# A change to a kernel

A Trainium2 kernel in Tile for eight cores. Each change is traced through the code before it is run; then its result is given, and at the end why.

## The inputs

From the reference program:

~~~python
kernel_name = 'mk_metaformer_d2_conv_nhwc128_02ee6d'
~~~

The reference program's inputs, by name, type and shape, before any split over the cores:

~~~text
x: bfloat16 [1, 256, 256, 128]
L0_conv_ln_scale: bfloat16 [128]
L0_conv_ln_bias: bfloat16 [128]
L0_conv_Wq: bfloat16 [128, 128]
L0_conv_Wk: bfloat16 [128, 128]
L0_conv_Wv: bfloat16 [128, 128]
L0_conv_Wb: bfloat16 [128, 4]
L0_conv_Wg: bfloat16 [128, 128]
L0_conv_Wo: bfloat16 [128, 128]
L0_ffn_W: bfloat16 [128, 128]
L0_ffn_V: bfloat16 [128, 128]
L0_ffn_gamma: bfloat16 [128]
L0_ffn_beta: bfloat16 [128]
L1_conv_ln_w: bfloat16 [128]
L1_conv_ln_b: bfloat16 [128]
L1_conv_W1: bfloat16 [256, 256]
L1_conv_b1: bfloat16 [256]
L1_conv_W2: bfloat16 [64, 64]
L1_conv_b2: bfloat16 [64]
L1_conv_W3: bfloat16 [4, 4]
L1_conv_b3: bfloat16 [4]
L1_conv_We: bfloat16 [128, 128]
L1_conv_be: bfloat16 [128]
L1_ffn_router_w: bfloat16 [128, 8]
L1_ffn_router_b: bfloat16 [8]
L1_ffn_expert_w: bfloat16 [8, 128, 128]
L1_ffn_expert_b: bfloat16 [8, 128]
~~~

## The kernel

This version passes the check below.

~~~python
from contextlib import ExitStack
from concourse import mybir
import concourse.bass as bass
from concourse.replica_groups import get_cc_xor_peer_info
import numpy as np
F32 = mybir.dt.float32
F16 = mybir.dt.float16
BF = mybir.dt.bfloat16
I32 = mybir.dt.int32
AF = mybir.ActivationFunctionType
OP = mybir.AluOpType
AX = mybir.AxisListType
GRP = [list(range(8))]
FTHR = 0.0
VMAX = 3900.0
CS = 15.8
KW = 8
CL = 16
NCH = 512
NCHS = 512
def input_shard_spec():
    return {"x": (None, ("core_a", "core_b", "hbm"), None, None)}
def _consts():
    g = np.arange(256)
    ah, aw = g // 16, g % 16
    r2 = np.zeros((64, 256), np.float32)
    r2[(ah // 2) * 8 + aw // 2, g] = 1
    k2 = (ah % 2) * 2 + aw % 2
    m2 = (k2[:, None] == k2[None, :]).astype(np.float32)
    r3 = np.zeros((4, 256), np.float32)
    r3[(ah // 8) * 2 + aw // 8, g] = 1
    k3 = (ah % 8) * 8 + aw % 8
    m3 = (k3[:, None] == k3[None, :]).astype(np.float32)
    sel = np.zeros((8, 16), np.float32)
    for r in range(8):
        if r > 0:
            sel[r, r - 1] = 1
            sel[r, 8] = 1
    return r2, m2, r3, m3, sel
class Ker:
    def __init__(self, tc, ins, outs, flag):
        self.tc, self.nc, self.ins, self.out, self.flag = tc, tc.nc, ins, outs[0], flag
        r2n, m2n, r3n, m3n, seln = _consts()
        it = self.nc.inline_tensor
        self.consts = [it(a, name=n) for a, n in ((r2n, "c_r2"), (m2n, "c_m2"), (r3n, "c_r3"), (m3n, "c_m3"), (seln, "c_sel"))]
    def rsqrt(self, pool, v, n, tag):
        nc = self.nc
        yi = pool.tile([128, n], I32, name=tag + "yi")
        nc.vector.tensor_scalar(out=yi[:], in0=v.bitcast(I32), scalar1=1, scalar2=None, op0=OP.logical_shift_right)
        nc.vector.tensor_scalar(out=yi[:], in0=yi[:], scalar1=-1, scalar2=0x5F3759DF, op0=OP.mult, op1=OP.add)
        y = yi[:].bitcast(F32)
        t = pool.tile([128, n], F32, name=tag + "t")
        r = pool.tile([128, n], F32, name=tag + "r")
        for it in range(2):
            nc.vector.tensor_tensor(out=t[:], in0=y, in1=y, op=OP.mult)
            nc.vector.tensor_tensor(out=t[:], in0=t[:], in1=v, op=OP.mult)
            nc.vector.tensor_scalar(out=t[:], in0=t[:], scalar1=-0.5, scalar2=1.5, op0=OP.mult, op1=OP.add)
            nc.vector.tensor_tensor(out=r[:], in0=t[:], in1=y, op=OP.mult)
            y = r[:]
        return r
    def ln_stats(self, pool, src, n, mul, eps, tag):
        nc = self.nc
        st = pool.tile([128, n, 6], F32, name=tag + "st")
        for t in range(n):
            nc.vector.bn_stats(out=st[:, t, :], in_=src[t])
        mean = pool.tile([128, n], F32, name=tag + "mean")
        var = pool.tile([128, n], F32, name=tag + "var")
        d = pool.tile([128, n], F32, name=tag + "d")
        nb = pool.tile([128, n], F32, name=tag + "nb")
        nc.gpsimd.tensor_tensor(out=mean[:], in0=st[:, :, 1], in1=st[:, :, 4], op=OP.add)
        nc.gpsimd.tensor_tensor(out=d[:], in0=st[:, :, 1], in1=st[:, :, 4], op=OP.subtract)
        nc.vector.tensor_tensor(out=var[:], in0=st[:, :, 2], in1=st[:, :, 5], op=OP.add)
        nc.gpsimd.tensor_tensor(out=d[:], in0=d[:], in1=d[:], op=OP.mult)
        nc.vector.tensor_scalar(out=var[:], in0=var[:], scalar1=mul / 128.0, scalar2=eps, op0=OP.mult, op1=OP.add)
        nc.vector.tensor_scalar(out=d[:], in0=d[:], scalar1=0.25 * mul, scalar2=None, op0=OP.mult)
        nc.vector.tensor_tensor(out=var[:], in0=var[:], in1=d[:], op=OP.add)
        nc.gpsimd.tensor_scalar(out=mean[:], in0=mean[:], scalar1=0.5, scalar2=None, op0=OP.mult)
        r = self.rsqrt(pool, var[:], n, tag)
        nc.vector.tensor_tensor(out=nb[:], in0=mean[:], in1=r[:], op=OP.mult)
        nc.vector.tensor_scalar(out=nb[:], in0=nb[:], scalar1=-1.0, scalar2=None, op0=OP.mult)
        return mean, r, nb
    def norm(self, eng, out, in_, mean, r, nb, t):
        nc = self.nc
        if eng in "vp":
            (nc.vector if eng == "v" else nc.gpsimd).tensor_scalar(out=out, in0=in_, scalar1=mean[:, t : t + 1], scalar2=r[:, t : t + 1], op0=OP.subtract, op1=OP.mult)
        else:
            nc.scalar.activation(out=out, in_=in_, func=AF.Identity, scale=r[:, t : t + 1], bias=nb[:, t : t + 1])
    def evac(self, k, out, in_):
        if k % 2 == 0:
            self.nc.vector.tensor_copy(out=out, in_=in_)
        else:
            self.nc.scalar.activation(out=out, in_=in_, func=AF.Copy)
    def run(self, safe):
        tc, nc, ins = self.tc, self.nc, self.ins
        mm = nc.tensor.matmul
        V, S, P = nc.vector, nc.scalar, nc.gpsimd
        d_r2, d_m2, d_r3, d_m3, d_sel = self.consts
        sfx = "_safe" if safe else ""
        pid = nc.sync.partition_id()
        with tc.sbuf_pool(name="cst" + sfx, bufs=1) as cp, tc.sbuf_pool(name="wk" + sfx, bufs=2) as wk, tc.sbuf_pool(name="big" + sfx, bufs=1) as bg:
            stk = ExitStack()
            pp = stk.enter_context(tc.psum_pool(name="ps" + sfx, bufs=2))
            psM = lambda dt=F32, n=512: pp.tile([128, n], dt, name="o", tag="o")
            psO = psM
            psT = lambda dt=F16, n=1024: pp.tile([128, n], dt, name="m", tag="m", bufs=1)
            psG = lambda: pp.tile([128, 512], F32, name="gr", tag="gram", bufs=1)
            psS = lambda: pp.tile([128, 1024], F32, name="s", tag="s")
            x = bg.tile([128, 32, 2, 128], BF, name="x", tag="X")
            xd = ins["x"][0].rearrange("i (p e) c -> p i e c", e=2)
            for g in range(4):
                nc.sync.dma_start(out=x[:, g * 8 : g * 8 + 8], in_=xd[:, g * 8 : g * 8 + 8])
            def load(nm, shape, view=None):
                t = cp.tile(shape, BF, name="ld_" + nm)
                nc.scalar.dma_start(out=t[:], in_=view if view is not None else ins[nm][:, :])
                return t
            def col(nm, n=128):
                t = cp.tile([n, 1], BF, name="ldc_" + nm)
                nc.scalar.dma_start(out=t[:], in_=ins[nm][:].rearrange("(c o) -> c o", o=1))
                f = cp.tile([n, 1], F32, name="ldf_" + nm)
                P.tensor_copy(out=f[:], in_=t[:])
                return t, f
            Wq, Wk, Wv, Wg, Wo = (load("L0_conv_" + n, [128, 128]) for n in ("Wq", "Wk", "Wv", "Wg", "Wo"))
            Wb = load("L0_conv_Wb", [128, 4])
            _, ls = col("L0_conv_ln_scale")
            lb, _ = col("L0_conv_ln_bias")
            Wf = load("L0_ffn_W", [128, 128])
            Vf = load("L0_ffn_V", [128, 128])
            _, gam = col("L0_ffn_gamma")
            _, bet = col("L0_ffn_beta")
            idf = cp.tile([128, 128], F32, name="idf")
            P.memset(idf[:], 1.0)
            P.affine_select(out=idf[:], in_=idf[:], pattern=[[-1, 128]], compare_op=OP.is_equal, fill=0.0, base=0, channel_multiplier=1)
            idh = cp.tile([128, 128], F16, name="idh")
            idb = cp.tile([128, 128], BF, name="idb")
            V.tensor_copy(out=idh[:], in_=idf[:])
            V.tensor_copy(out=idb[:], in_=idf[:])
            ones32 = cp.tile([128, 32], BF, name="ones32")
            P.memset(ones32[:], 2.0**-41)
            ncs = cp.tile([128, 1], F32, name="ncs")
            P.memset(ncs[:], -CS)
            oneh = cp.tile([128, 128], F16, name="oneh")
            P.memset(oneh[:], 1.0)
            onef = cp.tile([128, 1], F32, name="onef")
            P.memset(onef[:], 1.0)
            sc = 1.0 / 32**0.5
            wq, wk_, wg = (cp.tile([128, 128], F16, name="h" + n) for n in ("wq", "wk", "wg"))
            wvb = cp.tile([128, 132], F16, name="hwvb")
            wv, wb = wvb[:, 0:128], wvb[:, 128:132]
            V.tensor_scalar(out=wq[:], in0=Wq[:], scalar1=ls[:], scalar2=sc, op0=OP.mult, op1=OP.mult)
            for a, b_ in ((wk_[:], Wk), (wv, Wv), (wg[:], Wg), (wb, Wb)):
                V.tensor_scalar(out=a, in0=b_[:], scalar1=ls[:], scalar2=None, op0=OP.mult)
            wo = cp.tile([128, 128], BF, name="hwo")
            V.tensor_scalar(out=wo[:], in0=Wo[:], scalar1=2.0**-41, scalar2=None, op0=OP.mult)
            pq = psM()
            mm(pq[:, 0:1], lhsT=Wq[:], rhs=lb[:], start=True, stop=True)
            mm(pq[:, 1:2], lhsT=Wg[:], rhs=lb[:], start=True, stop=True)
            qb = cp.tile([128, 1], F32, name="qb")
            gb = cp.tile([128, 1], F32, name="gb")
            V.tensor_scalar(out=qb[:], in0=pq[:, 0:1], scalar1=sc, scalar2=None, op0=OP.mult)
            V.tensor_copy(out=gb[:], in_=pq[:, 1:2])
            mm(pq[:, 2:3], lhsT=Wv[:], rhs=lb[:], start=True, stop=True)
            vbc = cp.tile([128, 1], F32, name="vbc")
            V.tensor_copy(out=vbc[:], in_=pq[:, 2:3])
            wov = cp.tile([128, 128], F16, name="hwov")
            V.tensor_scalar(out=wov[:], in0=Wo[:], scalar1=vbc[:], scalar2=None, op0=OP.mult)
            znT = bg.tile([128, 64, 128], F16, name="znT", tag="A")
            qT = bg.tile([128, 32, 256], F16, name="qT", tag="B")
            kT = bg.tile([128, 32, 256], F16, name="kT", tag="C")
            tg = bg.tile([128, 32, 256], F16, name="tg", tag="E")
            vt = bg.tile([128, 64, 128], F16, name="vt", tag="D")
            bsend = bg.tile([128, 4, 2, 32], F16, name="bsend")
            for g in range(4):
                zn = wk.tile([128, 16, 128], F16, name="zn", tag="lnA")
                src = [x[:, g * 8 + t // 2, t % 2, :] for t in range(16)]
                mean, r, nb = self.ln_stats(wk, src, 16, 1 + 1e-5, 1e-11, "ln")
                for t in range(16):
                    self.norm("v" if t % 2 else "a", zn[:, t, :], src[t], mean, r, nb, t)
                for h in range(2):
                    pt = psM(F16, 1024)
                    for t in range(8):
                        nc.tensor.transpose(pt[:, t * 128 : t * 128 + 128], zn[:, h * 8 + t, :], idh[:])
                    t0 = g * 16 + h * 8
                    self.evac(h, znT[:, t0 : t0 + 8, :], pt[:].rearrange("p (t c) -> p t c", t=8))
                for h in range(4):
                    t0 = g * 16 + h * 4
                    pt = psS()
                    for t in range(4):
                        c0 = (t // 2) * 512 + (t % 2) * 132
                        mm(pt[:, c0 : c0 + 132], lhsT=znT[:, t0 + t, :], rhs=wvb[:], start=True, stop=True)
                    pt4 = pt[:].rearrange("p (a f) -> p a f", a=2)[:, :, 0:264].rearrange("p a (b c) -> p a b c", b=2)
                    self.evac(h, vt[:, t0 : t0 + 4, :].rearrange("p (a b) c -> p a b c", a=2), pt4[:, :, :, 0:128])
                    self.evac(h + 1, bsend[:].rearrange("p h e i -> p i e h")[:, t0 // 2 : t0 // 2 + 2], pt4[:, :, :, 128:132])
            brecv = wk.tile([128, 8, 256], F16, name="brecv", tag="srecv", bufs=1)
            with tc.collective(replica_groups=GRP, shared_outs=[brecv[:]], sems=1) as cc:
                inc = cc.remote_dma_broadcast_einops(brecv[:], bsend[:].rearrange("p h e i -> p (h e i)"), remote_sem=cc.sems[0], repeat="R p f -> S p R f")
                cc.wait_inc(cc.sems[0], inc, acquire=[brecv[:]])
            bT = bg.tile([128, 4, 2, 256], F16, name="bT", tag="bT")
            for h in range(4):
                for ej in range(2):
                    V.tensor_copy(
                        out=bT[:, h, :, ej * 128 : ej * 128 + 128].rearrange("p e (R m) -> p R e m", R=8),
                        in_=brecv[:].rearrange("p R (h e m f) -> p R h e m f", h=4, e=2, m=16)[:, :, h, :, :, ej],
                    )
            znf = znT[:].rearrange("p t c -> p (t c)")
            gsigs = []
            for n in range(16):
                c0 = slice(n * 512, n * 512 + 512)
                pt = psS()
                mm(pt[:, 0:512], lhsT=wq[:], rhs=znf[:, c0], start=True, stop=True)
                mm(pt[:, 512:1024], lhsT=wk_[:], rhs=znf[:, c0], start=True, stop=True)
                V.tensor_scalar(out=qT[:].rearrange("p i j -> p (i j)")[:, c0], in0=pt[:, 0:512], scalar1=qb[:], scalar2=None, op0=OP.add)
                self.evac(n, kT[:].rearrange("p i j -> p (i j)")[:, c0], pt[:, 512:1024])
                pg = psM()
                mm(pg[:], lhsT=wg[:], rhs=znf[:, c0], start=True, stop=True)
                gsig = S.activation(out=tg[:].rearrange("p i j -> p (i j)")[:, c0], in_=pg[:], func=AF.Sigmoid, bias=gb[:])
                gsigs.append(gsig)
            x1 = bg.tile([128, 64, 128], F16, name="x1", tag="F")
            xt = bg.tile([128, CL, NCH + 1], F16, name="xt", tag="G")
            gram = psG()
            nosync = mybir.DependencyInfo(mybir.DependencyClass.NoSync, mybir.DependencyReason.DATA)
            pl_ = S.preload_act_table_set("natural_log_exp_and_others")
            for sg in gsigs:
                tc.add_manual_dep(pl_.ins, sg.ins.name, nosync, reason="table order")
            pes, pos = {}, {}
            acc = cp.tile([128, 64], F32, name="acc")
            def scores(i, hp):
                ps = psS()
                for h2 in range(2):
                    mm(ps[:, h2 * 512 : h2 * 512 + 512], lhsT=idh[:], rhs=bT[:, hp * 2 + h2].rearrange("p e j -> p (e j)"), start=True, stop=True)
                for kt in range(2):
                    for h2 in range(2):
                        h = hp * 2 + h2
                        c0 = h2 * 512 + kt * 256
                        mm(ps[:, c0 : c0 + 256], lhsT=kT[32 * h : 32 * h + 32, i, kt * 128 : kt * 128 + 128], rhs=qT[32 * h : 32 * h + 32, i, :], start=False, stop=True, skip_group_check=True)
                pe = pes[i, hp] = wk.tile([128, 2, 2, 256], BF, name="pe", tag="pe", bufs=4)
                ex = S.activation(out=pe[:].rearrange("p a b c -> p (a b c)"), in_=ps[:], func=AF.Exp, bias=ncs[:], accum_out=acc[:, i * 2 + hp : i * 2 + hp + 1])
                tc.add_manual_dep(ex.ins, pl_.ins.name, nosync, reason="table order")
            def values(i):
                pe = [pes.pop((i, 0)), pes.pop((i, 1))]
                po = pos[i] = psO()
                for kt in range(2):
                    for h in range(4):
                        mm(po[32 * h : 32 * h + 32, 0:256], lhsT=vt[:, i * 2 + kt, 32 * h : 32 * h + 32], rhs=pe[h // 2][:, h % 2, kt, :], start=(kt == 0), stop=(kt == 1), skip_group_check=True)
                for kt in range(2):
                    for h in range(4):
                        mm(po[32 * h : 32 * h + 32, 256:512], lhsT=ones32[:], rhs=pe[h // 2][:, h % 2, kt, :], start=(kt == 0), stop=(kt == 1), skip_group_check=True)
            def finish_row(i):
                po = pos.pop(i)
                a = wk.tile([128, 256], F32, name="att")
                V.tensor_scalar(out=a[:], in0=po[:, 256:512], scalar1=2.0**63, scalar2=2.0**-63, op0=OP.min, op1=OP.max)
                S.activation(out=a[:], in_=a[:], func=AF.Ln)
                S.activation(out=a[:], in_=a[:], func=AF.Exp, scale=-1.0)
                V.tensor_tensor(out=a[:], in0=po[:, 0:256], in1=a[:], op=OP.mult)
                o = wk.tile([128, 256], BF, name="oT")
                P.tensor_tensor(out=o[:], in0=tg[:, i, :], in1=a[:], op=OP.mult)
                return po, o
            def project(i, po, o):
                for e in range(2):
                    ce = slice(e * 128, e * 128 + 128)
                    mm(po[:, ce], lhsT=tg[:, i, ce], rhs=wov[:], start=True, stop=False)
                    mm(po[:, ce], lhsT=o[:, ce], rhs=wo[:], start=False, stop=True)
                V.tensor_tensor(out=x1[:, i * 2 : i * 2 + 2, :], in0=po[:, 0:256].rearrange("p (e c) -> p e c", e=2), in1=x[:, i], op=OP.add)
            def ln2(i0):
                st = wk.tile([128, 8, 6], F32, name="l2st")
                for t in range(8):
                    V.bn_stats(out=st[:, t, :], in_=x1[:, i0 * 2 + t, :])
                mean, var, d = (wk.tile([128, 8], F32, name="l2" + n_) for n_ in ("mean", "var", "d"))
                P.tensor_tensor(out=mean[:], in0=st[:, :, 1], in1=st[:, :, 4], op=OP.add)
                P.tensor_tensor(out=d[:], in0=st[:, :, 1], in1=st[:, :, 4], op=OP.subtract)
                P.tensor_tensor(out=var[:], in0=st[:, :, 2], in1=st[:, :, 5], op=OP.add)
                P.tensor_tensor(out=d[:], in0=d[:], in1=d[:], op=OP.mult)
                P.tensor_scalar(out=mean[:], in0=mean[:], scalar1=0.5, scalar2=None, op0=OP.mult)
                P.tensor_scalar(out=d[:], in0=d[:], scalar1=32.0, scalar2=128.0 * 1e-5, op0=OP.mult, op1=OP.add)
                P.tensor_tensor(out=var[:], in0=var[:], in1=d[:], op=OP.add)
                S.activation(out=var[:], in_=var[:], func=AF.Ln, scale=1.0 / 128)
                S.activation(out=var[:], in_=var[:], func=AF.Exp, scale=-0.5)
                xn = wk.tile([128, 8, 129], F16, name="xn", tag="xn", bufs=2)
                P.memset(xn[:, :, 128:129], 1.0)
                for t in range(8):
                    eng = V if t % 2 else P
                    eng.tensor_scalar(out=xn[:, t, 0:128], in0=x1[:, i0 * 2 + t, :], scalar1=mean[:, t : t + 1], scalar2=var[:, t : t + 1], op0=OP.subtract, op1=OP.mult)
                return xn
            def tr2(i0, xn):
                pt = psT()
                for t in range(8):
                    tt = i0 * 2 + t
                    nc.tensor.transpose(pt[:, t * 128 : t * 128 + 128], xn[:, t, 0:128], idh[:])
                    mm(gram[:, 0:129], lhsT=xn[:, t, 0:128], rhs=xn[:, t, :], start=(tt == 0), stop=(tt == 63), skip_group_check=True)
                for k in range(4):
                    ii = i0 + k
                    V.tensor_copy(
                        out=xt[:, :, 1 + ii * 16 : 17 + ii * 16].rearrange("p (m e) q -> p e q m", e=2),
                        in_=pt[:, k * 256 : k * 256 + 256].rearrange("p (e q m) -> p e q m", e=2, q=16),
                    )
            wof = cp.tile([128, 128], F16, name="hwof") if safe else None
            if safe:
                V.tensor_copy(out=wof[:], in_=Wo[:])
            def safe_row(i):
                po = psO()
                for jt in range(2):
                    cj = slice(jt * 128, jt * 128 + 128)
                    for h in range(4):
                        ps = psS()
                        for kt in range(2):
                            mm(ps[:, kt * 128 : kt * 128 + 128], lhsT=bT[:, h, kt, cj], rhs=idh[:], start=True, stop=True)
                        mm(ps[:, 512:768], lhsT=qT[32 * h : 32 * h + 32, i, cj], rhs=kT[32 * h : 32 * h + 32, i, :], start=True, stop=True)
                        sb = wk.tile([128, 256], F32, name="att")
                        V.tensor_copy(out=sb[:], in_=ps[:, 0:256])
                        V.tensor_tensor(out=sb[:], in0=sb[:], in1=ps[:, 512:768], op=OP.add)
                        m = wk.tile([128, 1], F32, name="smax")
                        V.tensor_reduce(out=m[:], in_=sb[:], axis=AX.X, op=OP.max)
                        V.tensor_scalar(out=sb[:], in0=sb[:], scalar1=m[:], scalar2=None, op0=OP.subtract)
                        S.activation(out=sb[:], in_=sb[:], func=AF.Exp)
                        V.tensor_reduce(out=m[:], in_=sb[:], axis=AX.X, op=OP.add)
                        V.reciprocal(out=m[:], in_=m[:])
                        pn = wk.tile([128, 256], F16, name="oT")
                        V.tensor_scalar(out=pn[:], in0=sb[:], scalar1=m[:], scalar2=None, op0=OP.mult)
                        pt = psT()
                        for kt in range(2):
                            nc.tensor.transpose(pt[:, kt * 128 : kt * 128 + 128], pn[:, kt * 128 : kt * 128 + 128], idh[:])
                        pe = wk.tile([128, 2, 128], F16, name="pe", tag="pe", bufs=4)
                        V.tensor_copy(out=pe[:].rearrange("p a c -> p (a c)"), in_=pt[:, 0:256])
                        for kt in range(2):
                            mm(po[32 * h : 32 * h + 32, cj], lhsT=vt[:, i * 2 + kt, 32 * h : 32 * h + 32], rhs=pe[:, kt, :], start=(kt == 0), stop=(kt == 1), skip_group_check=True)
                o = wk.tile([128, 256], F16, name="oT")
                V.tensor_tensor(out=o[:], in0=po[:, 0:256], in1=tg[:, i, :], op=OP.mult)
                px = psO()
                for e in range(2):
                    ce = slice(e * 128, e * 128 + 128)
                    mm(px[:, ce], lhsT=tg[:, i, ce], rhs=wov[:], start=True, stop=False)
                    mm(px[:, ce], lhsT=o[:, ce], rhs=wof[:], start=False, stop=True)
                V.tensor_tensor(out=x1[:, i * 2 : i * 2 + 2, :], in0=px[:, 0:256].rearrange("p (e c) -> p e c", e=2), in1=x[:, i], op=OP.add)
            if safe:
                for i in range(32):
                    safe_row(i)
                    if i % 4 == 3:
                        tr2(i - 3, ln2(i - 3))
            fin, lns = {}, {}
            for u in range(0 if safe else 64 + 16):
                i, kt = u // 2, u % 2
                if i < 32:
                    scores(i, kt)
                if kt == 1 and 1 <= i < 33:
                    values(i - 1)
                if kt == 1 and 0 <= i - 1 < 32:
                    fin[i - 1] = finish_row(i - 1)
                if kt == 0 and 0 <= i - 3 < 32:
                    project(i - 3, *fin.pop(i - 3))
                    if (i - 3) % 4 == 3:
                        lns[i - 6] = ln2(i - 6)
                if kt == 1 and (i - 8) in lns:
                    tr2(i - 8, lns.pop(i - 8))
            assert not lns and not fin
            NS = 129 + KW // 2
            ssend = wk.tile([128, NS], F32, name="ssend", bufs=1)
            V.tensor_copy(out=ssend[:, 0:129], in_=gram[:, 0:129])
            V.tensor_copy(out=ssend[:, 129:NS].bitcast(F16), in_=xt[:, CL - KW : CL, NCH])
            srecv = wk.tile([128, 8, NS], F32, name="srecv", tag="srecv", bufs=1)
            with tc.collective(replica_groups=GRP, shared_outs=[srecv[:]], sems=1) as cc:
                inc = cc.remote_dma_broadcast_einops(srecv[:], ssend[:], remote_sem=cc.sems[0], repeat="R p f -> S p R f")
                cc.wait_inc(cc.sems[0], inc, acquire=[srecv[:]])
            sel = cp.tile([128, 16], F32, name="sel")
            nc.sync.dma_start(out=sel[:], in_=d_sel[bass.ds(pid, 1), :].broadcast_to([128, 16]))
            hm = wk.tile([128, KW, 8], F32, name="hm")
            V.tensor_tensor(out=hm[:], in0=srecv[:, :, 129:NS].bitcast(F16).rearrange("p r k -> p k r"), in1=sel[:, 0:8].rearrange("p (o r) -> p o r", o=1).broadcast_to([128, KW, 8]), op=OP.mult)
            with nc.allow_low_precision(reason="one-hot pick"):
                V.tensor_reduce(out=xt[:, CL - KW : CL, 0], in_=hm[:], axis=AX.X, op=OP.add)
            gs = wk.tile([128, 129], F32, name="gs", bufs=1)
            V.tensor_reduce(out=gs[:], in_=srecv[:, :, 0:129].rearrange("p r f -> p f r"), axis=AX.X, op=OP.add)
            V.tensor_scalar(out=gs[:], in0=gs[:], scalar1=1.0 / 65536, scalar2=None, op0=OP.mult)
            good = cp.tile([128, 2], F32, name="good")
            if not safe:
                fz = wk.tile([128, 129], F32, name="fz", bufs=1)
                V.tensor_scalar(out=fz[:], in0=gs[:], scalar1=0.0, scalar2=0.0, op0=OP.mult, op1=OP.is_equal)
                V.tensor_reduce(out=good[:, 0:1], in_=fz[:], axis=AX.X, op=OP.min)
            WfT = cp.tile([128, 128], F32, name="WfT")
            pw = psM(BF, 1024)
            nc.tensor.transpose(pw[:, 0:128], Wf[:], idb[:])
            nc.tensor.transpose(pw[:, 128:256], Vf[:], idb[:])
            V.tensor_copy(out=WfT[:], in_=pw[:, 0:128])
            VT = cp.tile([128, 128], BF, name="VT")
            V.tensor_copy(out=VT[:], in_=pw[:, 128:256])
            p1 = psM()
            mm(p1[:, 0:128], lhsT=gs[:, 0:128], rhs=WfT[:], start=True, stop=True)
            mm(p1[:, 128:129], lhsT=WfT[:], rhs=gs[:, 128:129], start=True, stop=True)
            pr = wk.tile([128, 128], F32, name="pr")
            V.tensor_tensor(out=pr[:], in0=p1[:, 0:128], in1=WfT[:], op=OP.mult)
            mw = wk.tile([128, 1], F32, name="mw")
            V.tensor_copy(out=mw[:], in_=p1[:, 128:129])
            p2 = psM()
            mm(p2[:, 0:1], lhsT=pr[:], rhs=onef[:], start=True, stop=True)
            vv = wk.tile([128, 1], F32, name="vv")
            V.tensor_tensor(out=vv[:], in0=mw[:], in1=mw[:], op=OP.mult)
            V.tensor_tensor(out=vv[:], in0=p2[:, 0:1], in1=vv[:], op=OP.subtract)
            V.tensor_scalar(out=vv[:], in0=vv[:], scalar1=0.0, scalar2=1e-5, op0=OP.max, op1=OP.add)
            ra = self.rsqrt(wk, vv[:], 1, "bn")
            av = wk.tile([128, 1], F32, name="av")
            V.tensor_tensor(out=av[:], in0=ra[:], in1=gam[:], op=OP.mult)
            bb = wk.tile([128, 1], F32, name="bb")
            V.tensor_tensor(out=bb[:], in0=av[:], in1=mw[:], op=OP.mult)
            V.tensor_tensor(out=bb[:], in0=bet[:], in1=bb[:], op=OP.subtract)
            ws = wk.tile([128, 128], F16, name="ws")
            V.tensor_scalar(out=ws[:], in0=Wf[:], scalar1=av[:], scalar2=None, op0=OP.mult)
            pw2 = psM(F16, 1024)
            nc.tensor.transpose(pw2[:, 0:128], ws[:], idh[:])
            wsT = wk.tile([128, 128], F16, name="wsT")
            V.tensor_copy(out=wsT[:], in_=pw2[:, 0:128])
            ys = bg.tile([128, NCH, CL], F16, name="ys", tag="A")
            if not safe:
                yw = [wk.tile([128, NCH], F16, name=f"yw{q}", bufs=1) for q in range(2)]
                V.memset(yw[0][:], 0.5)
                for t in range(-KW, CL):
                    for gr in range(2):
                        c0 = gr * 256
                        pz = psS()
                        off = 1 if t >= 0 else 0
                        mm(pz[:, 0:256], lhsT=wsT[:], rhs=xt[:, t % CL, off + c0 : off + c0 + 256], start=True, stop=False)
                        k = t + KW
                        prev = yw[k % 2][:, c0 : c0 + 256] if t <= 0 else ys[:, c0 : c0 + 256, t - 1]
                        mm(pz[:, 0:256], lhsT=VT[:], rhs=prev, start=False, stop=True)
                        dst = yw[(k + 1) % 2][:, c0 : c0 + 256] if t < 0 else ys[:, c0 : c0 + 256, t]
                        S.activation(out=dst, in_=pz[:, 0:256], func=AF.Sigmoid, bias=bb[:])
                        if t == -1 and gr == 0:
                            V.tensor_tensor(out=yw[(k + 1) % 2][:, 0:1], in0=yw[(k + 1) % 2][:, 0:1], in1=sel[:, 8:9], op=OP.mult)
            else:
                yb = wk.tile([128, CL], F16, name="yb", bufs=1)
                V.memset(yb[:], 0.0)
                for rnd in range(8):
                    with tc.For_i(0, NCHS, 1) as ci:
                        for t in range(CL):
                            pz = psS()
                            mm(pz[:, 0:1], lhsT=wsT[:], rhs=xt[:, t, bass.ds(ci + 1, 1)], start=True, stop=False)
                            mm(pz[:, 0:1], lhsT=VT[:], rhs=yb[:, (t - 1) % CL : (t - 1) % CL + 1], start=False, stop=True)
                            S.activation(out=yb[:, t : t + 1], in_=pz[:, 0:1], func=AF.Sigmoid, bias=bb[:])
                        V.tensor_copy(out=ys[:, bass.ds(ci, 1), :].rearrange("p o t -> p (o t)"), in_=yb[:])
                    if rnd < 7:
                        es = wk.tile([128, 1], F32, name="es", bufs=1)
                        er = wk.tile([128, 8], F32, name="er", bufs=1)
                        V.tensor_copy(out=es[:], in_=yb[:, CL - 1 : CL])
                        with tc.collective(replica_groups=GRP, shared_outs=[er[:]], sems=1) as cc:
                            inc = cc.remote_dma_broadcast_einops(er[:], es[:], remote_sem=cc.sems[0], repeat="R p f -> S p (R f)")
                            cc.wait_inc(cc.sems[0], inc, acquire=[er[:]])
                        ec = wk.tile([128, 8], F32, name="ec", bufs=1)
                        V.tensor_tensor(out=ec[:], in0=er[:], in1=sel[:, 0:8], op=OP.mult)
                        V.tensor_reduce(out=es[:], in_=ec[:], axis=AX.X, op=OP.add)
                        V.tensor_copy(out=yb[:, CL - 1 : CL], in_=es[:])
            stk.close()
            stk = ExitStack()
            pp = stk.enter_context(tc.psum_pool(name="pt" + sfx, bufs=2))
            psY = lambda: pp.tile([128, 512], F32, name="y", tag="y", bufs=4)
            x2 = bg.tile([128, 2, 8, 2, 256], F16, name="x2", tag="E")
            x2t = x2[:].rearrange("p a s b (e c) -> p (a s b e) c", e=2)
            for n in range(8):
                pt = psM(F16, 1024)
                for t in range(8):
                    tt = n * 8 + t
                    i, e = tt // 2, tt % 2
                    nc.tensor.transpose(pt[:, t * 128 : t * 128 + 128], ys[:, i * 16 : i * 16 + 16, :].rearrange("p q m -> p (q m)")[:, e : 256 : 2], idh[:])
                V.tensor_tensor(out=x2t[:, n * 8 : n * 8 + 8, :], in0=pt[:].rearrange("p (t c) -> p t c", t=8), in1=x1[:, n * 8 : n * 8 + 8, :], op=OP.add)
            land2 = nc.dram_tensor("land2" + sfx, [2, 8, 2, 128, 256], F16)
            xg = bg.tile([128, 2, 2, 16, 128], F16, name="xg", tag="A")
            with tc.collective(replica_groups=GRP, shared_outs=[land2[:, :, :, :, :]], sems=2) as cc:
                tot = [0, 0]
                for be in range(2):
                    for al in range(2):
                        tot[be] += cc.remote_dma_broadcast_einops(land2[be, :, al], x2[:, al, :, be, :], remote_sem=cc.sems[be], rearrange="R p S f -> S R p f")
                for be in range(2):
                    cc.wait_inc(cc.sems[be], tot[be], acquire=[land2[be]])
                    for gt in range(2):
                        nc.sync.dma_start(
                            out=xg[:, gt, be].rearrange("p w c -> p (w c)"),
                            in_=land2[be, gt * 4 : gt * 4 + 4].rearrange("r a p f -> (r a p f)").rearrange("(q f) -> q f", q=128),
                        )
            if not safe:
                kb = wk.tile([128, 32], F32, name="kb", bufs=1)
                V.tensor_reduce(out=kb[:], in_=kT[:], axis=AX.X, op=OP.add)
                kblk = wk.tile([128, 4, 288], F16, name="kblk", bufs=1)
                P.memset(kblk[:], 0.0)
                for h in range(4):
                    hs = slice(32 * h, 32 * h + 32)
                    V.tensor_scalar(out=kblk[hs].rearrange("p a (b s) -> p a b s", s=36)[:, :, :, h], in0=kb[hs].rearrange("p (a b) -> p a b", a=4), scalar1=1.0 / 256, scalar2=None, op0=OP.mult)
                bi = wk.tile([128, 4, 128], F16, name="bi", bufs=1)
                P.memset(bi[:], 0.0)
                for h in range(4):
                    P.memset(bi[:, h].rearrange("p (q f) -> p q f", f=4)[:, :, h], 1.0 / 256)
                pj = psG()
                for h in range(4):
                    for kt in range(2):
                        mm(pj[:, 0:256], lhsT=bi[:, h, :], rhs=bT[:, h, kt, :], start=(h + kt == 0), stop=True, skip_group_check=True)
                for a in range(4):
                    for b in range(8):
                        mm(pj[32 * a : 32 * a + 32, 0:256], lhsT=kblk[:, a, b * 32 : b * 32 + 32], rhs=qT[:, a * 8 + b, :], start=False, stop=True, skip_group_check=True)
                ms = wk.tile([128, 2], F32, name="ms", bufs=1)
                mr = wk.tile([128, 16], F32, name="mr", bufs=1)
                V.tensor_reduce(out=ms[:, 0:1], in_=pj[:, 0:256], axis=AX.X, op=OP.min)
                V.tensor_reduce(out=ms[:, 1:2], in_=acc[:], axis=AX.X, op=OP.max)
                V.tensor_scalar(out=ms[:, 0:1], in0=ms[:, 0:1], scalar1=CS - 20.7, scalar2=None, op0=OP.is_ge)
                V.tensor_scalar(out=ms[:, 1:2], in0=ms[:, 1:2], scalar1=2.0**96, scalar2=None, op0=OP.is_le)
                with tc.collective(replica_groups=GRP, shared_outs=[mr[:]], sems=1) as cc:
                    inc = cc.remote_dma_broadcast_einops(mr[:], ms[:], remote_sem=cc.sems[0], repeat="R p f -> S p (R f)")
                    cc.wait_inc(cc.sems[0], inc, acquire=[mr[:]])
                V.tensor_reduce(out=ms[:, 0:1], in_=mr[:], axis=AX.X, op=OP.min)
                V.tensor_tensor(out=good[:, 0:1], in0=good[:, 0:1], in1=ms[:, 0:1], op=OP.mult)
                gv = None
                for k in range(5):
                    pv = psM()
                    mm(pv[:, 0:128], lhsT=(Vf if k == 0 else gv)[:], rhs=(Vf if k == 0 else gv)[:], start=True, stop=True)
                    gv = wk.tile([128, 128], F32, name="gv")
                    V.tensor_copy(out=gv[:], in_=pv[:, 0:128])
                gq = wk.tile([128, 128], F32, name="pr")
                V.tensor_tensor(out=gq[:], in0=gv[:], in1=gv[:], op=OP.mult)
                V.tensor_reduce(out=good[:, 1:2], in_=gq[:], axis=AX.X, op=OP.add)
                pf_ = psM()
                mm(pf_[0:1, 0:2], lhsT=onef[:], rhs=good[:], start=True, stop=True)
                g2 = wk.tile([1, 2], F32, name="g2", bufs=1)
                V.tensor_scalar(out=g2[:, 0:1], in0=pf_[0:1, 0:1], scalar1=127.5, scalar2=None, op0=OP.is_ge)
                V.tensor_scalar(out=g2[:, 1:2], in0=pf_[0:1, 1:2], scalar1=VMAX, scalar2=None, op0=OP.is_le)
                V.tensor_tensor(out=g2[:, 0:1], in0=g2[:, 0:1], in1=g2[:, 1:2], op=OP.mult)
                V.tensor_scalar(out=self.flag[:], in0=g2[:, 0:1], scalar1=0.5, scalar2=FTHR, op0=OP.is_lt, op1=OP.add)
            W1 = [load("L1_conv_W1", [128, 256], None if False else ins["L1_conv_W1"][k * 128 : k * 128 + 128, :]) for k in range(1)]
            W1b = cp.tile([128, 256], BF, name="ld_W1b")
            nc.scalar.dma_start(out=W1b[:], in_=ins["L1_conv_W1"][128:256, :])
            W1 = [W1[0], W1b]
            W2 = load("L1_conv_W2", [64, 64])
            W3 = load("L1_conv_W3", [4, 4])
            We = load("L1_conv_We", [128, 128])
            b1 = cp.tile([128, 2], BF, name="ld_b1")
            nc.scalar.dma_start(out=b1[:], in_=ins["L1_conv_b1"][:].rearrange("(t p) -> p t", p=128), allow_slow_non_contiguous=True)
            b2, _ = col("L1_conv_b2", 64)
            b3, _ = col("L1_conv_b3", 4)
            R2 = cp.tile([64, 256], BF, name="R2")
            P.dma_start(out=R2[:], in_=d_r2[:, :])
            R3 = cp.tile([4, 256], BF, name="R3")
            P.dma_start(out=R3[:], in_=d_r3[:, :])
            mk2 = cp.tile([128, 2, 256], BF, name="mk2")
            P.dma_start(out=mk2[:], in_=d_m2[:, :].rearrange("(t p) g -> p t g", p=128))
            mk3 = cp.tile([128, 2, 256], BF, name="mk3")
            P.dma_start(out=mk3[:], in_=d_m3[:, :].rearrange("(t p) g -> p t g", p=128))
            pa = psM(BF, 1024)
            nc.tensor.transpose(pa[0:64, 0:64], W2[:], idb[0:64, 0:64])
            nc.tensor.transpose(pa[:, 128:256], We[:], idb[:])
            W2T = cp.tile([64, 64], BF, name="W2T")
            V.tensor_copy(out=W2T[:], in_=pa[0:64, 0:64])
            WeT = cp.tile([128, 128], F16, name="WeT")
            V.tensor_copy(out=WeT[:], in_=pa[:, 128:256])
            pu = psM()
            mm(pu[0:64, 0:256], lhsT=W2T[:], rhs=R2[:], start=True, stop=True)
            U2 = cp.tile([64, 256], BF, name="U2")
            V.tensor_copy(out=U2[:], in_=pu[0:64, 0:256])
            pu3 = psM()
            mm(pu3[0:4, 0:256], lhsT=W3[:], rhs=R3[:], start=True, stop=True)
            U3 = cp.tile([4, 256], BF, name="U3")
            V.tensor_copy(out=U3[:], in_=pu3[0:4, 0:256])
            M2 = cp.tile([128, 2, 256], BF, name="M2")
            M3T = cp.tile([128, 2, 256], BF, name="M3T")
            for (R, U, mk, dst) in ((R2, U2, mk2, M2), (R3, U3, mk3, M3T)):
                for t in range(2):
                    pm = psM()
                    mm(pm[:, 0:256], lhsT=R[:, t * 128 : t * 128 + 128], rhs=U[:], start=True, stop=True)
                    V.tensor_tensor(out=dst[:, t, :], in0=pm[:, 0:256], in1=mk[:, t, :], op=OP.mult)
            AT = cp.tile([128, 2, 256], F16, name="AT")
            MT = cp.tile([128, 2, 256], F16, name="MT")
            for (L, Rr, dst) in ((None, M3T, AT), (W1, AT, MT)):
                for t in range(2):
                    pm = psM()
                    for q in range(2):
                        lh = M2[:, q, t * 128 : t * 128 + 128] if L is None else L[q][:, t * 128 : t * 128 + 128]
                        mm(pm[:, 0:256], lhsT=lh, rhs=Rr[:, q, :], start=(q == 0), stop=(q == 1))
                    V.tensor_copy(out=dst[:, t, :], in_=pm[:, 0:256])
            b2e = cp.tile([128, 2], BF, name="b2e")
            pm = psM()
            for t in range(2):
                mm(pm[:, t : t + 1], lhsT=R2[:, t * 128 : t * 128 + 128], rhs=b2[:], start=True, stop=True)
            V.tensor_copy(out=b2e[:], in_=pm[:, 0:2])
            pbc = psM()
            for q in range(2):
                mm(pbc[0:1, 0:256], lhsT=b1[:, q : q + 1], rhs=AT[:, q, :], start=(q == 0), stop=False)
            for q in range(2):
                mm(pbc[0:1, 0:256], lhsT=b2e[:, q : q + 1], rhs=M3T[:, q, :], start=False, stop=False)
            mm(pbc[0:1, 0:256], lhsT=b3[:], rhs=R3[:], start=False, stop=True)
            bc = cp.tile([1, 256], F16, name="bc")
            V.tensor_copy(out=bc[:], in_=pbc[0:1, 0:256])
            pse = psM()
            mm(pse[0:1, 0:128], lhsT=oneh[:, 0:1], rhs=WeT[:], start=True, stop=True)
            sWe = cp.tile([1, 128], F16, name="sWe")
            V.tensor_copy(out=sWe[:], in_=pse[0:1, 0:128])
            beR = cp.tile([33, 128], BF, name="beR")
            cbL = cp.tile([128, 2, 128], F16, name="cbL")
            cbR = cp.tile([128, 2, 128], F16, name="cbR")
            P.memset(cbL[:], 0.0)
            P.memset(cbR[:], 0.0)
            P.memset(cbL[32:33], 1.0)
            P.tensor_copy(out=cbL[0:1].rearrange("p t c -> p (t c)"), in_=bc[:])
            nc.scalar.dma_start(out=beR[32:33, :], in_=ins["L1_conv_be"][:].rearrange("(o c) -> o c", o=1))
            for t in range(2):
                P.tensor_copy(out=cbR[0:1, t, :], in_=sWe[:])
                P.tensor_copy(out=cbR[32:33, t, :], in_=beR[32:33, :])
            def rowb(nm, n=128):
                t = cp.tile([128, n], BF, name="rb_" + nm)
                nc.scalar.dma_start(out=t[:], in_=ins[nm][:].rearrange("(o c) -> o c", o=1).broadcast_to([128, n]))
                return t
            lw = rowb("L1_conv_ln_w")
            lbb = rowb("L1_conv_ln_b")
            u = bg.tile([128, 2, 2, 16, 128], F16, name="u", tag="D")
            x3 = bg.tile([128, 2, 2, 16, 128], F16, name="x3", tag="E")
            def ln3(b, hf):
                w0 = hf * 8
                src = [xg[:, t // 8, b, w0 + t % 8, :] for t in range(16)]
                mean, r, nb = self.ln_stats(wk, src, 16, 1 + 1e-5, 1e-11, "ln")
                h = wk.tile([128, 16, 128], F16, name="h3", tag="lnA")
                for t in range(16):
                    self.norm("v" if t % 2 else ("a" if t % 4 else "p"), h[:, t, :], src[t], mean, r, nb, t)
                V.tensor_tensor(out=h[:], in0=h[:], in1=lw[:].rearrange("p (o c) -> p o c", o=1).broadcast_to([128, 16, 128]), op=OP.mult)
                for g in range(2):
                    P.tensor_tensor(out=h[:, g * 8 : g * 8 + 8], in0=h[:, g * 8 : g * 8 + 8], in1=lbb[:].rearrange("p (o c) -> p o c", o=1).broadcast_to([128, 8, 128]), op=OP.add)
                    S.activation(out=u[:, g, b, w0 : w0 + 8, :], in_=h[:, g * 8 : g * 8 + 8], func=AF.Gelu)
            def mix(b, hf):
                for w2 in range(hf * 4, hf * 4 + 4):
                    pm = psY()
                    for k in range(2):
                        for gt in range(2):
                            mm(pm[:, k * 256 : k * 256 + 256], lhsT=u[:, gt, b, w2 * 2 + k, :], rhs=MT[:, gt, :], start=(gt == 0), stop=(gt == 1))
                    mT = wk.tile([128, 2, 2, 128], F16, name="mT")
                    self.evac(1, mT[:].rearrange("p a b c -> p (a b c)"), pm[:, 0:512])
                    pc = psM()
                    for kt in range(2):
                        mm(pc[:, kt * 256 : kt * 256 + 256], lhsT=cbL[:, kt, :], rhs=cbR[:].rearrange("p t c -> p (t c)"), start=True, stop=True)
                        for k in range(2):
                            c0 = (kt * 2 + k) * 128
                            mm(pc[:, c0 : c0 + 128], lhsT=mT[:, k, kt, :], rhs=WeT[:], start=False, stop=True, skip_group_check=True)
                    V.tensor_tensor(out=x3[:, :, b, w2 * 2 : w2 * 2 + 2, :], in0=pc[:].rearrange("p (a k c) -> p a k c", a=2, k=2), in1=xg[:, :, b, w2 * 2 : w2 * 2 + 2, :], op=OP.add)
            Ew = cp.tile([128, 8, 128], BF, name="Ew")
            nc.scalar.dma_start(out=Ew[:], in_=ins["L1_ffn_expert_w"][:, :, :].rearrange("e d c -> d e c"))
            Eb = cp.tile([128, 128], BF, name="Ebp")
            P.memset(Eb[:], 0.0)
            nc.scalar.dma_start(out=Eb[0:8, :], in_=ins["L1_ffn_expert_b"][:, :])
            gTs = [bg.tile([128, 16, 128], F16, name="gT0", tag="bT"), wk.tile([128, 16, 128], F16, name="gT1", tag="srecv", bufs=1)]
            for q in range(2):
                P.memset(gTs[q][:], 0.0)
            Rw = load("L1_ffn_router_w", [128, 8])
            rb = rowb("L1_ffn_router_b", 8)
            rbt = cp.tile([128, 8], F32, name="rbt")
            P.iota(rbt[:].bitcast(I32), pattern=[[1, 8]], base=0, channel_multiplier=0)
            rbi = cp.tile([128, 8], F32, name="rbi")
            V.tensor_scalar(out=rbi[:], in0=rbt[:].bitcast(I32), scalar1=-1e-6, scalar2=None, op0=OP.mult)
            V.tensor_tensor(out=rbi[:], in0=rbi[:], in1=rb[:], op=OP.add)
            ot = bg.tile([128, 2, 2, 16, 128], BF, name="ot", tag="X")
            ov = self.out[0].rearrange("(k a s b) (aw u f) c -> k b a aw s u (f c)", k=2, a=8, s=8, aw=16, u=2)
            def route(b, hf):
                w0 = hf * 8
                src = [x3[:, t // 8, b, w0 + t % 8, :] for t in range(16)]
                mean, r, nb = self.ln_stats(wk, src, 16, 1.0, 1e-5, "ln")
                xn4 = wk.tile([128, 16, 128], F16, name="xn4", tag="lnA")
                xnT = wk.tile([128, 16, 128], F16, name="xnT")
                for t in range(16):
                    self.norm("v" if t % 2 else "a", xn4[:, t, :], src[t], mean, r, nb, t)
                for q in range(2):
                    pt = psM(F16, 1024)
                    for t in range(8):
                        nc.tensor.transpose(pt[:, t * 128 : t * 128 + 128], xn4[:, q * 8 + t, :], idh[:])
                    self.evac(q, xnT[:, q * 8 : q * 8 + 8, :], pt[:].rearrange("p (t c) -> p t c", t=8))
                pl = psM()
                for t in range(16):
                    mm(pl[:, t * 8 : t * 8 + 8], lhsT=xnT[:, t, :], rhs=Rw[:], start=True, stop=True)
                L = wk.tile([128, 16, 8], F32, name="L")
                D = wk.tile([128, 16, 8], F32, name="D")
                m1 = wk.tile([128, 16], F32, name="m1")
                g1 = wk.tile([128, 16], F32, name="g1")
                bc8 = lambda a_: a_[:].rearrange("p (t o) -> p t o", o=1).broadcast_to([128, 16, 8])
                V.tensor_tensor(out=L[:], in0=pl[:, 0:128].rearrange("p (t e) -> p t e", e=8), in1=rbi[:].rearrange("p (o e) -> p o e", o=1).broadcast_to([128, 16, 8]), op=OP.add)
                V.tensor_reduce(out=m1[:], in_=L[:], axis=AX.X, op=OP.max)
                V.tensor_tensor(out=D[:], in0=L[:], in1=bc8(m1), op=OP.subtract)
                V.tensor_scalar(out=L[:], in0=D[:], scalar1=0.0, scalar2=-1e30, op0=OP.is_ge, op1=OP.mult)
                V.tensor_tensor(out=L[:], in0=L[:], in1=D[:], op=OP.add)
                V.tensor_reduce(out=m1[:], in_=L[:], axis=AX.X, op=OP.max)
                S.activation(out=g1[:], in_=m1[:], func=AF.Tanh, scale=-0.5)
                V.tensor_tensor(out=L[:], in0=L[:], in1=bc8(m1), op=OP.is_ge)
                V.tensor_scalar(out=m1[:], in0=g1[:], scalar1=-0.5, scalar2=0.5, op0=OP.mult, op1=OP.add)
                V.tensor_scalar(out=g1[:], in0=g1[:], scalar1=0.5, scalar2=0.5, op0=OP.mult, op1=OP.add)
                gt_ = wk.tile([128, 16, 8], F32, name="gates")
                V.scalar_tensor_tensor(out=gt_[:], in0=D[:], scalar=0.0, in1=bc8(g1), op0=OP.is_ge, op1=OP.mult)
                V.tensor_tensor(out=L[:], in0=L[:], in1=bc8(m1), op=OP.mult)
                V.tensor_tensor(out=gt_[:], in0=gt_[:], in1=L[:], op=OP.add)
                gh = wk.tile([128, 16, 8], F16, name="gh")
                V.tensor_copy(out=gh[:], in_=gt_[:])
                gT = gTs[hf]
                for q in range(2):
                    pg = psM(F16, 1024)
                    for t in range(8):
                        nc.tensor.transpose(pg[0:8, t * 128 : t * 128 + 128], gh[:, q * 8 + t, :], idh[:])
                    self.evac(q, gT[0:8, q * 8 : q * 8 + 8, :], pg[0:8, :].rearrange("p (t c) -> p t c", t=8))
                return xnT, gt_, gh, gT
            def experts(b, hf, xnT, gt_, gh, gT):
                w0 = hf * 8
                for t4 in range(4):
                    pf = psT(F32, 512) if t4 % 2 == 0 else psG()
                    for t1 in range(4):
                        t = t4 * 4 + t1
                        yg = wk.tile([128, 8, 128], F16, name="yg", tag="pe", bufs=4)
                        py = [psY(), psY()]
                        for hh in (1, 0):
                            mm(py[hh][:], lhsT=xnT[:, t, :], rhs=Ew[:, hh * 4 : hh * 4 + 4, :].rearrange("p e c -> p (e c)"), start=True, stop=True)
                        bcg = lambda g_, e0, e1: g_[:, t, e0:e1].rearrange("p (e o) -> p e o", o=1).broadcast_to([128, e1 - e0, 128])
                        S.activation(out=yg[:, 6:8, :].rearrange("p e c -> p (e c)"), in_=py[1][:, 256:512], func=AF.Copy)
                        P.tensor_tensor(out=yg[:, 6:8, :], in0=yg[:, 6:8, :], in1=bcg(gh, 6, 8), op=OP.mult)
                        for e in range(4, 6):
                            S.activation(out=yg[:, e, :], in_=py[1][:, (e - 4) * 128 : (e - 3) * 128], func=AF.Copy, scale=gt_[:, t, e : e + 1])
                        V.tensor_tensor(out=yg[:, 0:4, :], in0=py[0][:].rearrange("p (e c) -> p e c", e=4), in1=bcg(gt_, 0, 4), op=OP.mult)
                        fo = pf[:, t1 * 128 : t1 * 128 + 128]
                        for e in range(8):
                            mm(fo, lhsT=idh[:], rhs=yg[:, e, :], start=(e == 0), stop=False)
                        mm(fo, lhsT=gT[:, t, :], rhs=Eb[:], start=False, stop=True)
                    kt = t4 // 2
                    wq_ = w0 + (t4 % 2) * 4
                    V.tensor_tensor(out=ot[:, kt, b, wq_ : wq_ + 4, :], in0=pf[:].rearrange("p (t c) -> p t c", t=4), in1=x3[:, kt, b, wq_ : wq_ + 4, :], op=OP.add)
                    if t4 % 2 == 1:
                        pc_ = (b * 2 + hf) * 2 + kt
                        rv = bg.tile([128, 8, 1024], BF, name="rv", tag="CBFGADCB"[pc_])
                        piece = ot[:, kt, b, w0 : w0 + 8].rearrange("p w c -> p (w c)")
                        with tc.collective(replica_groups=GRP, shared_outs=[rv[:]], sems=1, stream=f"g{pc_}") as cc:
                            inc = cc.remote_dma_broadcast_einops(rv[:], piece, remote_sem=cc.sems[0], repeat="R p f -> S p R f")
                            cc.wait_inc(cc.sems[0], inc, acquire=[rv[:]])
                        for a8 in range(8):
                            nc.sync.dma_start(out=ov[kt, b, a8, :, :, hf], in_=rv[a8 * 16 : a8 * 16 + 16])
            ph = [(b, hf) for b in range(2) for hf in range(2)]
            rt = {}
            for step in ("l0", "l1", "m0", "r0", "l2", "m1", "r1", "e0", "l3", "m2", "r2", "e1", "m3", "r3", "e2", "e3"):
                g = int(step[1])
                if step[0] == "l":
                    ln3(*ph[g])
                elif step[0] == "m":
                    mix(*ph[g])
                elif step[0] == "r":
                    rt[g] = route(*ph[g])
                else:
                    experts(*ph[g], *rt.pop(g))
            stk.close()
def kernel(tc, ins, outs):
    nc = tc.nc
    with tc.sbuf_pool(name="flg", bufs=1) as fp:
        flag = fp.tile([1, 1], I32, name="flag")
        k = Ker(tc, ins, outs, flag)
        k.run(False)
        bad = nc.values_load(flag[0:1, 0:1], min_val=0, max_val=1)
        with tc.If(bad > 0):
            k.run(True)
~~~

## The check

Each version is built for the chip and then run in the instruction-level simulator with its race detector on. The run must end, and the outputs must be finite and agree with the reference within bounds. A version can fail by a data race, a semaphore race, a deadlock, NaN or inf, wrong values, a read of memory that it has not written, or a refusal by the build. The simulator fills memory that was never written with NaN and refuses most reads of bytes that still belong to an earlier tile. Tile gives a tile its slot at its first write; tiles of one tag take their slots in the order in which the code first writes them, while other ready work may be reordered; a deadlock over slots is found when the kernel is built.

## Change 1, to the kernel above

~~~diff
--- before.py
+++ after.py
@@ -713,15 +713,27 @@
                     kt = t4 // 2
                     wq_ = w0 + (t4 % 2) * 4
                     V.tensor_tensor(out=ot[:, kt, b, wq_ : wq_ + 4, :], in0=pf[:].rearrange("p (t c) -> p t c", t=4), in1=x3[:, kt, b, wq_ : wq_ + 4, :], op=OP.add)
-                    if t4 % 2 == 1:
-                        pc_ = (b * 2 + hf) * 2 + kt
-                        rv = bg.tile([128, 8, 1024], BF, name="rv", tag="CBFGADCB"[pc_])
-                        piece = ot[:, kt, b, w0 : w0 + 8].rearrange("p w c -> p (w c)")
-                        with tc.collective(replica_groups=GRP, shared_outs=[rv[:]], sems=1, stream=f"g{pc_}") as cc:
-                            inc = cc.remote_dma_broadcast_einops(rv[:], piece, remote_sem=cc.sems[0], repeat="R p f -> S p R f")
-                            cc.wait_inc(cc.sems[0], inc, acquire=[rv[:]])
-                        for a8 in range(8):
-                            nc.sync.dma_start(out=ov[kt, b, a8, :, :, hf], in_=rv[a8 * 16 : a8 * 16 + 16])
+            def send(pieces):
+                rvs, srcs = [], []
+                for b, hf, kt in pieces:
+                    rvs.append(bg.tile([128, 8, 1024], BF, name="rv", tag="CBFGADCB"[(b * 2 + hf) * 2 + kt]))
+                    srcs.append(ot[:, kt, b, hf * 8 : hf * 8 + 8].rearrange("p w c -> p (w c)"))
+                with tc.collective(replica_groups=GRP, shared_outs=[r_[:] for r_ in rvs], sems=len(rvs)) as cc:
+                    for arm in tc.SwitchCoreId([mybir.EngineType.Pool, mybir.EngineType.SP], n=128):
+                        me = arm.logical % 8
+                        if me:
+                            to = get_cc_xor_peer_info(arm.logical, me)
+                            for rv, src, sem in zip(rvs, srcs, cc.sems):
+                                cc.remote_dma(rv[:, me, :], src, remote_sem=sem, pid=to.peer_pid, routing_id=to.peer_routing_id, dma_engine_mask=to.peer_dma_mask)
+                        else:
+                            cc.wait_entry_barrier(synchronizes=[r_[:] for r_ in rvs])
+                            inc = sum(get_cc_xor_peer_info(arm.logical + r, r).peer_dma_mask.bit_count() for r in range(1, 8))
+                            for rv, src in zip(rvs, srcs):
+                                nc.sync.dma_start(out=rv[:, 0, :], in_=src)
+                            for (b, hf, kt), rv, sem in zip(pieces, rvs, cc.sems):
+                                cc.wait_inc(sem, inc, acquire=[rv[:]])
+                                for a8 in range(8):
+                                    nc.sync.dma_start(out=ov[kt, b, a8, :, :, hf], in_=rv[a8 * 16 : a8 * 16 + 16])
             ph = [(b, hf) for b in range(2) for hf in range(2)]
             rt = {}
             for step in ("l0", "l1", "m0", "r0", "l2", "m1", "r1", "e0", "l3", "m2", "r2", "e1", "m3", "r3", "e2", "e3"):
@@ -734,6 +746,7 @@
                     rt[g] = route(*ph[g])
                 else:
                     experts(*ph[g], *rt.pop(g))
+                    send([(*ph[g], kt) for kt in range(2)])
             stk.close()
 def kernel(tc, ins, outs):
     nc = tc.nc
~~~

### Trace

1. The diff by hunk.
 - Hunk 1, in `experts`: removes the `t4 % 2 == 1` block, which held one collective per `(b, hf, kt)`. That block broadcast `piece` to all eight cores, waited, and sent eight SP DMAs from `rv` to `ov`.
 - Hunk 1, new `send(pieces)`: takes two `rv` tiles (tags from "CBFGADCB") and opens one collective with two semaphores and no `stream`. It switches on core id over Pool and SP. Cores with `me != 0` issue `cc.remote_dma`. Core 0 waits, copies its own piece and stores `ov`.
 - Hunk 2: calls `send` after each `experts`, with kt 0 and 1.

2. Indices of the gather. `to = get_cc_xor_peer_info(arm.logical, me)` with `me = arm.logical % 8`. For logical 1 the peer is 1^1 = 0. For logical 5 it is 5^5 = 0. For logical 13, `me` is 5 and 13^5 = 8, the first core of its group. Every sender therefore targets rank 0 and writes `rv[:, me, :]`, rows 1 to 7. Rank 0 fills row 0 by `nc.sync.dma_start(out=rv[:, 0, :], in_=src)`. All eight rows of 1024 bf16 have a writer. The removed `repeat="R p f -> S p R f"` put sender R at row R, so the layout is unchanged.

3. Source slices. `ot[:, kt, b, hf*8 : hf*8+8]` equals the old `w0 : w0+8`, 8*128 = 1024 elements. For kt = 0 the writes are those of t4 = 0 and 1 (`wq_` = w0 and w0+4). For kt = 1 they are t4 = 2 and 3. Both pairs are traced before `send`, so each piece is whole when its dependency clears. The kt = 0 piece merely leaves later.

4. Tags. First trip, (0,0): index 0 is C and index 1 is B. Middle trip, (1,0): indices 4 and 5 are A and D. Last, (1,1): indices 6 and 7 are C and B again. Could A or D still be needed as `xg` or `u`? The step order puts "m3" before "e2", and `mix` for phase 3 is the last reader of both. C and B first held kT and qT, last read in `kb` and the `pj` matmuls, both traced earlier. F held x1, last read when x2 was formed, and G held xt, last read by the scan. On e3, C and B are reused after the e0 stores that read them on SP. Each `rv` takes 8*1024*2 = 16384 bytes per partition, as before, so no slot grows.

5. Can two tiles of one collective need slots that wait on each other? (0,0) takes C and B, (0,1) F and G, (1,0) A and D, (1,1) C and B. The two tags in a call differ, and none depends on the other. The predecessors of the second C and B are released by stores inside the first `send`, which does not wait on the last. No cycle shows.

6. Can a sender write rank 0's `rv` while it still holds kT or earlier rows? Rank 0 has `cc.wait_entry_barrier(synchronizes=[r_[:] for r_ in rvs])` before its own DMA, and `shared_outs` names both tiles for the entry handshake. Sender arms have no explicit barrier line. The passing broadcasts also rely on the collective's entry for remote readiness without one. The internals of `cc.remote_dma` are not printed, so this cannot be settled further; the printed form gives no sign of a missing handshake.

7. Semaphore count. Rank 0 computes `inc` over r = 1..7 of the mask bit count for the pair (logical+r, r), which is the same call each sender makes: for sender r, `arm.logical` is the base plus r and `me` is r. Mask and expected count therefore come from equal arguments. Piece 0 uses `cc.sems[0]` and piece 1 `cc.sems[1]`, by the same zip on both sides. Could a partial total satisfy the wait? The Trainium skill's DMA page says that each participating engine posts a +1 after its own data and that only the full sum means all data landed. The wait is for the sum over all seven senders, and within one `send` no other transfer uses that semaphore. So the count closes, provided a remote DMA posts one per mask bit, which the code itself presumes.

8. Row 0 and the stores. The local copy and the eight stores are both on SP. The Trainium skill's DMA page warns that two DMAs on one queue are not ordered for read-after-write. Here Tile tracks the write of `rv[:, 0, :]` against the reads `rv[a8*16 : a8*16+16]` and supplies the semaphore. Remote rows are covered by `acquire=[rv[:]]`. Each `ov` slice is [16, 8, 1024], as before.

9. Engine legality. SP issues plain bf16 DMAs, SBUF to SBUF and SBUF to DRAM, with no cast and no PSUM. The switch lists Pool and SP, and no other compute engine has an instruction in the arms. `get_cc_xor_peer_info` is already imported.

10. The removed waits. Cores 1 to 7 no longer receive or acquire `rv`, and they no longer write `self.out`. They read no `rv` bytes either, so nothing unwritten is consumed there. Is each core's own output compared? The printed code has no output sharding, and each core used to write the complete tensor, so the eight copies were replicas. If the check takes rank 0's copy, the result is whole. If it reads all eight, seven were never written and hold NaN. The printed lines do not show which.

11. Collective order. With no `stream`, all four sends share the default stream with the earlier collectives. Every core traces them in the order e0, e1, e2, e3, so ranks do not cross. Sender arms wait for nothing from later phases, and rank 0 waits only on sends of the same phase.

12. Weighing. Layout, slots, counts and order close. The riskiest new access is the remote write into rank 0's `rv[:, me, :]`, closed by the entry barrier and by `cc.wait_inc(sem, inc, acquire=[rv[:]])`. The residual risk is the unwritten outputs on cores 1 to 7, which would show as NaN, and after it the unseen builder rules for the arms. The forecast is a pass, with moderate confidence.

Verdict before the run: it passes the check (chance of passing: 62 in 100).

### Result

The version failed with a semaphore race.

~~~text
concourse.bass_interp.WorkerRaceCondition: Worker process crashed during simulation: 1 (exit code 1), 2 (exit code 1), 6 (exit code 1)
Worker 1 raised bass_rust.SemaphoreRace: core 2 (I-5334) increments semaphore 255:monotonic_255 from 80 to 82 and is ordered neither after Pool (I-4203)'s wait for it >= 80 nor after core 0 (I-4192) (incremented it to 66), core 1 (I-4192) (incremented it to 68), core 2 (I-4192) (incremented it to 70), core 5 (I-4192) (incremented it to 72), core 3 (I-4192) (incremented it to 74), core 6 (I-4192) (incremented it to 76), core 4 (I-4192) (incremented it to 78), core 7 (I-4192) (incremented it to 80), which that wait counted: on hardware it may land first and be what that wait saw instead.
(The other workers' errors are in this exception's `raised`, and on stderr.)
~~~

## Trying a fix

The message says that core 2's I-5334 raises semaphore 255 from 80 to 82, ordered neither after Pool's wait for 80 nor after the eight increments of 2 that took it from 64 to 80. By default `cc.wait_inc` executes nothing, so the Pool wait is likely an entry wait. Four default-stream collectives precede `send` (bsend, ssend, land2, mr); at 16 signals each they leave 64, the first `send` makes 80, and 82 likely opens the second. Cores 1 to 7 receive nothing in a gather, so nothing makes core 2's next signal follow another core's earlier wait. The change dropped `stream=f"g{pc_}"`, which gave each collective its own stream. A repair must separate every `send` from the default stream and from the others: one stream per phase.

~~~diff
--- before.py
+++ after.py
@@ -719,5 +719,5 @@
                     rvs.append(bg.tile([128, 8, 1024], BF, name="rv", tag="CBFGADCB"[(b * 2 + hf) * 2 + kt]))
                     srcs.append(ot[:, kt, b, hf * 8 : hf * 8 + 8].rearrange("p w c -> p (w c)"))
-                with tc.collective(replica_groups=GRP, shared_outs=[r_[:] for r_ in rvs], sems=len(rvs)) as cc:
+                with tc.collective(replica_groups=GRP, shared_outs=[r_[:] for r_ in rvs], sems=len(rvs), stream=f"g{b * 2 + hf}") as cc:
                     for arm in tc.SwitchCoreId([mybir.EngineType.Pool, mybir.EngineType.SP], n=128):
                         me = arm.logical % 8
~~~

After the loop over `pieces`, `b` and `hf` name the phase, so streams g0 to g3 are each opened once in the fast run, and no later `send`'s signal can reach a count that an earlier wait used. Four streams replace eight, with the same eight data slots, so the semaphore total should fit. Still open are the handshake of `cc.remote_dma` in the sender arms, the peers that `get_cc_xor_peer_info` returns, and the unwritten outputs on cores 1 to 7. A pass is somewhat more likely than not. Chance of passing: 69 in 100.

The patched version passed the check.

The run confirms that one stream per `send` removes the report; it was not run on a chip. It does not show which counter semaphore 255 is: the entry wait is a guess at lines not printed, and "16 signals each" should read eight increments of 2. For the check the patch cures the fault, by separate counters and no added waits. It gives up the default stream, not the gather. The try's "A repair must separate every `send`" is too strong: an added order of the later increment after the wait, or after the increments that the wait counted, would also meet the rule. `run(True)` would reuse g0 to g3.

## Why change 1 failed

A semaphore only counts, so an increment is safe for a `>=` wait when it is ordered after that wait, or after the increments that the wait counted. The message gives this rule. Equal program order on all cores supplies neither order, since the wait and the increment are on different cores.

One reading of the shared counter fits the total. As an entry counter, four earlier rounds give 64 and the first `send` gives 80. The Pool wait favours it, because `cc.wait_inc` executes nothing by default. It needs one stream shared by collectives that do not order each other.

Before the change each output collective named its own stream, so its entry counter was used once in a fast run and no later increment could meet an earlier wait on it. The patch restores that separation and so cures the fault for the check.

On a chip. Only the checker objects to this; by the code and the pages no harm to the result on a chip follows (not run).

The trace in hindsight. Step 7 counted only the piece semaphores: "no other transfer uses that semaphore". It was checked only inside one `send`, through the `zip`. Step 11 then stated the fact that matters, that "all four sends share the default stream with the earlier collectives", and closed it with "ranks do not cross".

The printed code showed the risk: the removed block named a stream per piece, while the `brecv`, `srecv`, `land2` and `mr` collectives name none.

Step 11's "rank 0 waits only on sends of the same phase" was false too. On a shared counter the wait's total includes every earlier collective's count, and by default `cc.wait_inc` itself does not hold the core. Step 12's "counts and order close" rested on these two steps, and neither looked at the entry counter.

Step 10's worry about the outputs of cores 1 to 7 stands unchanged in the patched version, which passed, so it was not a fault under this check.

To carry over. When a change puts collectives on one shared stream, as dropping `stream=` does, list the collectives on it, add up their counts, those of the entry handshake included, and ask what orders each new remote increment after every earlier wait on that counter, or after the increments that the wait counted. Equal trace order on all cores is no answer.
